# A change to a kernel

A Trainium2 kernel in raw Bass. Each change is traced through the code before it is run; then its result is given, and at the end why.

## The inputs

From the reference program:

~~~python
kernel_name = 'mk_pixart_seq_d1_seqx_r4_5fe24f'
~~~

The reference program's inputs, by name, type and shape:

~~~text
x: float32 [16, 256, 256]
cond_1024: float32 [16, 256]
ctx_1024: float32 [16, 256, 256]
L0_xcond_W_mod: float32 [256, 1536]
L0_xcond_b_mod: float32 [1536]
L0_xcond_W_qkv: float32 [256, 768]
L0_xcond_b_qkv: float32 [768]
L0_xcond_W_proj: float32 [256, 256]
L0_xcond_b_proj: float32 [256]
L0_xcond_W_qc: float32 [256, 256]
L0_xcond_b_qc: float32 [256]
L0_xcond_W_kvc: float32 [256, 512]
L0_xcond_b_kvc: float32 [512]
L0_xcond_W_cproj: float32 [256, 256]
L0_xcond_b_cproj: float32 [256]
L0_xcond_W_mlp1: float32 [256, 1024]
L0_xcond_b_mlp1: float32 [1024]
L0_xcond_W_mlp2: float32 [1024, 256]
L0_xcond_b_mlp2: float32 [256]
~~~

## The kernel

This version passes the check below. Parts that the changes do not touch are left out, as marked.

~~~python
import concourse.bass as bass
from concourse import mybir
from contextlib import ExitStack
fp32 = mybir.dt.float32
f32r = mybir.dt.float32r
ALU = mybir.AluOpType
ACT = mybir.ActivationFunctionType
AXIS = mybir.AxisListType
B, N, H, NH, MLP = 16, 256, 256, 16, 1024
HD = H // NH
CB = H // 128
NB = N // 128
FB = MLP // 128
PAIRS = NH // 2
EPS = 1e-6
SCALE = HD ** -0.5
HI, LO = 0, 1
NSCAN, NPV, NBANK = 2, 2, 2
FIRST, LAST = -1, B + 2
SP_PLAN = {
    "A": [("gate_a", 0, 1), ("gate_m", -3, 4), ("max_y1", -2, 8), ("x_in", 2, 9), ("k_x", 1, 10), ("q_y0", -1, 12),
          ("max_x0", 0, 13), ("q_x", 1, 15), ("q_y1", -1, 15)],
    "B": [("max_x1", 0, 0), ("c_in", 1, 1), ("max_y0", -1, 4), ("k_y", 0, 4), ("out", -3, 4)],
}
PE_PLAN = {
    "A": [("up0a", -3, 0), ("up1a", -3, 0), ("up0b", -3, 0), ("up1b", -3, 0), ("pv_x3", -1, 1), ("max_y1", -2, 1),
          ("v_xa", 0, 2), ("v_xb", 0, 2), ("T_x", 1, 3), ("up2a", -3, 3), ("up2b", -3, 5), ("out_xa", -1, 5),
          ("out_xb", -1, 5), ("k_xa", 1, 7), ("k_xb", 1, 7), ("up3a", -3, 7), ("up3b", -3, 7), ("pv_y0", -2, 7),
          ("T_y", -1, 8), ("max_x0", 0, 9), ("pv_y1", -2, 9), ("q_ya", -1, 9), ("q_yb", -1, 9), ("q_xa", 1, 12),
          ("q_xb", 1, 13), ("pv_y2", -2, 14)],
    "B": [("pv_y3", -2, 0), ("max_x1", 0, 0), ("v_ya", -1, 1), ("v_yb", -1, 1), ("down0a", -3, 1), ("down0b", -3, 3),
          ("T_c", 0, 3), ("out_ya", -2, 5), ("out_yb", -2, 5), ("pv_x0", 0, 5), ("k_ya", 0, 7), ("k_yb", 0, 7),
          ("max_y0", -1, 8), ("pv_x1", 0, 8), ("T_m", -2, 10), ("down1a", -3, 12), ("down1b", -3, 14),
          ("pv_x2", 0, 14)],
}
ACT_PLAN = {
    "A": [("up0", -3, 0), ("up1", -3, 0), ("max_y1", -2, 2), ("v_x", 0, 2), ("T_x", 1, 3), ("up2", -3, 5),
          ("k_x", 1, 6), ("up3", -3, 7), ("T_y", -1, 7), ("q_y", -1, 9), ("max_x0", 0, 9), ("q_x", 1, 13)],
    "B": [("max_x1", 0, 0), ("v_y", -1, 2), ("T_c", 0, 3), ("k_y", 0, 7), ("max_y0", -1, 8), ("T_m", -2, 12)],
}
DVE_PLAN = {
    "A": [("pt_x1", -1, 0), ("pn_x1", -1, 1), ("po_x1", -1, 3), ("stats_c", 0, 4), ("out_x", -1, 5),
          ("stats_y", -1, 5), ("norm_y", -1, 7), ("k_x", 1, 7), ("T_y", -1, 8), ("pt_y0", -2, 8), ("q_y", -1, 10),
          ("pn_y0", -2, 15), ("q_x", 1, 15), ("po_y0", -2, 15)],
    "B": [("pt_y1", -2, 1), ("pn_y1", -2, 1), ("po_y1", -2, 3), ("down0", -3, 3), ("T_c", 0, 4), ("out_y", -2, 5),
          ("stats_m", -2, 5), ("k_y", 0, 8), ("pt_x0", 0, 10), ("pn_x0", 0, 12), ("down1", -3, 13),
          ("stats_x", 2, 15), ("po_x0", 0, 15)],
}
POOL_PLAN = {
    "A": [("gate", -1, 0), ("norm_x", 1, 3), ("T_x", 1, 4), ("x2_bias", -3, 4), ("x_bias", 0, 5), ("root_y", -1, 15)],
    "B": [("norm_c", 0, 0), ("sum0", -3, 6), ("norm_m", -2, 6), ("T_m", -2, 10), ("sum1", -3, 11),
          ("x1_bias", -1, 13)],
}
BANKED = {"up0", "up1", "up2", "up3", "max_x0", "max_x1", "max_y0", "max_y1", "out_x", "out_y", "T_c", "T_y", "T_x",
          "T_m", "k_x", "q_x", "k_y", "q_y", "v_x", "v_y", "down0", "down1"}
HALVED = BANKED - {"T_c", "T_y", "T_x", "T_m", "max_x0", "max_x1", "max_y0", "max_y1"}
def within(b):
    return 0 <= b < B
def counts():
    use, scans, scores, groups, n = {}, {}, {}, {}, [0, 0, 0, 0]
    filled = []
    for t in range(FIRST, LAST + 1):
        for letter, scan, attend in (("A", ("x", t), ("y", t - 2)), ("B", ("y", t - 1), ("x", t))):
            if within(scan[1]):
                scans[scan] = n[1]
                n[1] += NH
            if within(attend[1]):
                scores[attend] = n[2]
                n[2] += NH
            for name, shift, _ in PE_PLAN[letter]:
                if not within(t + shift):
                    continue
                stage = name[:-1] if name[:-1] in HALVED else name
                if stage in BANKED and name[-1] != "b":
                    use[stage, t + shift] = n[0]
                    n[0] += 1
                if stage in BANKED and name[-1] != "a":
                    filled.append(use[stage, t + shift])
                if name[:2] == "pv":
                    assert n[3] == scores[name[3], t + shift] // 4 + int(name[4])
                    groups[name, t + shift] = n[3]
                    n[3] += 1
    assert filled == list(range(n[0]))
    return use, scans, scores, groups
USE, SCANS, SCORES, GROUPS = counts()
USER = {n: stage for stage, n in USE.items()}
def build(nc, x, ctx_in, cond, bias, rows_in, bv_rows, wm1, wm2, wqk, wvx, wqc, wkvc, wo, wup, wdown, out):
    def head_of(half, g, j):
        return (2 * (2 * half + g) + j // 2) + PAIRS * (j % 2)
    def wait(eng, sem, value):
        if value > 0:
            eng.wait_ge(sem, value)
    es = ExitStack()
    with es:
        def sb(name, shape, dt=fp32):
            return es.enter_context(nc.sbuf_tensor(name, shape, dt))
        def sem(name):
            return es.enter_context(nc.semaphore(name))
        def dram(name, shape, dt=fp32):
            return nc.dram_tensor(name, shape, dt, kind="Internal").ap()
        W = sb("W", [128, 2, 5120], f32r)
        def weight(start, blocks, cols):
            return [W[:, part, start:start + blocks * cols].rearrange("p (c n) -> p c n", c=blocks)
                    for part in (HI, LO)]
# ... lines 105 to 112 left out
        QS = {"x": [sb(f"QS_x{i}", [128, PAIRS, N], f32r) for i in range(2)],
              "y": [sb("QS_y", [128, PAIRS, N], f32r)] * 2}
        KS = {s: [sb(f"KS_{s}{i}", [128, PAIRS, N], f32r) for i in range(2)] for s in "xy"}
        SQ = {s: sb(f"SQ_{s}", [128, 2, 2, N], f32r) for s in "xy"}
        SK = sb("SK", [128, 2, 2, N], f32r)
        V = {s: sb(f"V_{s}", [128, NB, NH, 32]) for s in "xy"}
        P = sb("P", [128, 8, NB, N])
        xT = {k: sb(f"xT_{k}", [128, 2, CB, N], f32r) for k in "xyc"}
        xT["m"] = xT["y"]
        xn = {k: sb(f"xn_{k}", [128, NB, H]) for k in "xy"}
        xn["c"], xn["m"] = xn["x"], xn["y"]
        xm = sb("xm", [128, CB, N])
        HH = sb("HH", [128, FB, N])
        x_in = [sb(f"x_in{i}", [128, NB, H]) for i in range(2)]
        c_in = sb("c_in", [128, NB, H])
        x_bias = sb("x_bias", [128, NB, H])
        x1 = sb("x1", [128, NB, H])
        x1_bias = sb("x1_bias", [128, NB, H])
        x2 = sb("x2", [128, NB, H])
        x2_bias = sb("x2_bias", [128, NB, H])
        y = sb("y", [128, NB, H])
        PT = sb("PT", [128, 2, 8, 32])
        PN = sb("PN", [128, 8, 2, HD])
        OT = sb("OT", [128, 2, N])
        rsum = sb("rsum", [128, 2, 8])
        MX = {s: sb(f"MX_{s}", [128, 2, NB, 2, PAIRS // 2], f32r) for s in "xy"}
        MT = [sb(f"MT{i}", [PAIRS, N], f32r) for i in range(2)]
        stats = {k: sb(f"stats_{k}", [128, NB, 6]) for k in "xycm"}
        mv = {k: sb(f"mv_{k}", [128, NB, 2]) for k in "xycm"}
        var_eps = {k: sb(f"var_eps_{k}", [128, NB]) for k in "xycm"}
        rstd = {k: sb(f"rstd_{k}", [128, NB]) for k in "xycm"}
        minus_half = sb("minus_half", [128, NB])
        eps = sb("eps", [128, NB])
        ident = sb("ident", [128, 128])
        bias_cols = sb("bias_cols", [128, 28])
        bc_c = sb("bc_c", [128, H])
        gate_a = sb("gate_a", [128, 2, H])
        gate_m = sb("gate_m", [128, 2, H])
        silu = sb("silu", [128, 4, CB * B])
        mod_all = sb("mod_all", [128, B, 8])
        bv = sb("bv", [128, 2, 2, B])
        flat_P = P[:, :, :, :].rearrange("p a b c -> p (a b c)")
        raw_m1 = flat_P[:, 0:1024].rearrange("p (c n) -> p c n", c=CB)
        raw_m2 = flat_P[:, 1024:3072].rearrange("p (c n) -> p c n", c=CB)
        raw_qk = flat_P[:, 3072:4096]
        flat_V = V["y"][:, :, :, :].rearrange("p a h d -> p (a h d)")
        raw_v, raw_qc, raw_kvc = flat_V[:, 0:512], flat_V[:, 512:1024], flat_P[:, 0:1024]
        raw_up = HH[:, :, :].rearrange("p a b -> p (a b)")
        rows = HH[0:B, 0:5, :]
        d_gate = dram("d_gate", (B, 4 * H))
        d_c = dram("d_c", (1, H))
        scan_bank = [es.enter_context(nc.psum_tensor(f"scan{i}", [128, 512], fp32)) for i in range(NSCAN)]
        score_bank = [es.enter_context(nc.psum_tensor(f"score{i}", [128, 512], fp32)) for i in range(2)]
        pv_bank = [es.enter_context(nc.psum_tensor(f"pv{i}", [128, 512], fp32)) for i in range(NPV)]
        bank = [es.enter_context(nc.psum_tensor(f"bank{i}", [128, 512], fp32)) for i in range(NBANK)]
        s_ident = sem("s_ident")
        s_ones = sem("s_ones")
        s_cond = sem("s_cond")
# ... lines 171 to 185 left out
        s_x, s_c = [sem(f"s_x_in{i}") for i in range(2)], sem("s_c")
        s_gate_a, s_gate_m = sem("s_gate_a"), sem("s_gate_m")
        s_out = sem("s_out")
        s_load = {k: sem(f"s_load_{k}") for k in ("q_x", "k_x", "q_y0", "q_y1", "k_y")}
        s_row = {s: [sem(f"s_row_{s}{i}") for i in range(2)] for s in "xy"}
        s_full = sem("s_full")
        s_hi = {k: sem(f"s_hi_{k}") for k in ("T_y", "T_c", "q_x", "k_x", "q_y", "k_y")}
        s_lo = {k: sem(f"s_lo_{k}") for k in ("q_x", "k_x", "q_y", "k_y")}
        s_xm = {k: sem(f"s_xm_{k}") for k in "xm"}
        s_xT_hi = {k: sem(f"s_xT_hi_{k}") for k in "xm"}
        s_xT = {k: sem(f"s_xT_{k}") for k in "xycm"}
        s_V = {s: sem(f"s_V_{s}") for s in "xy"}
        s_MT = {s: [sem(f"s_MT_{s}{i}") for i in range(2)] for s in "xy"}
        s_HH = sem("s_HH")
# ... lines 200 to 202 left out
        s_stats = {k: sem(f"s_stats_{k}") for k in "xycm"}
        s_mv = {k: sem(f"s_mv_{k}") for k in "xycm"}
        s_ve = {k: sem(f"s_ve_{k}") for k in "xycm"}
        s_rstd = {k: sem(f"s_rstd_{k}") for k in "xycm"}
        s_xn = {k: sem(f"s_xn_{k}") for k in "xycm"}
# ... lines 208 to 213 left out
        MODC, QXC, KXC, QYC, KYC, MLPC = 0, 12, 14, 16, 18, 20
        PARTS = ((HI, HI), (HI, LO), (LO, HI))
        RAW = ((raw_qk, 0), (raw_v, 1024), (raw_qc, 1536), (raw_kvc, 2048), (raw_up, 3072))
        LOADS = 6 * 16
        def full(eng, name, b):
            n = USE[name, b]
            eng.wait_ge(s_full, n + 1)
            return bank[n % NBANK]
        def emptied(name, b):
            kind, s = name[:2], name[2:]
            if kind == "up":
                return s_HH, FB // 2 * b + int(s) + 1
            if kind == "ma":
                return s_MT[name[4]][int(name[5])], b + 1
            if kind == "do":
                return s_y[int(name[4])], b + 1
            return {"T_x": s_xm["x"], "T_m": s_xm["m"], "T_y": s_xT["y"], "T_c": s_xT["c"], "v_x": s_V["x"],
                    "v_y": s_V["y"], "out_x": s_x1, "out_y": s_x2, **s_lo}[name], b + 1
        def run(plan, letter, t, slot, tasks):
            for s in range(NH):
                slot(s)
                for name, shift, at in plan[letter]:
                    if at == s and within(t + shift):
                        tasks[name](t + shift)
        def half_index(s, b, half):
            return GROUPS[f"pv_{s}{2 * half}", b] // 2
        @block.sync
        def _(sp):
            sp.dma_start(x_in[0][:, :, :], x[0].rearrange("(a p) c -> p a c", p=128)).then_inc(s_x[0], 16)
            sp.dma_start(bias_cols[:, :], bias).then_inc(s_bias, 16)
            sp.dma_start(raw_qk, wqk).then_inc(s_raw[0], 16)
            sp.dma_start(raw_v, wvx).then_inc(s_raw[1], 16)
            sp.dma_start(raw_m2, wm2).then_inc(s_wm[1], 16)
            sp.dma_start(rows, rows_in).then_inc(s_rows, 16)
            for i, s in enumerate("xy"):
                sp.dma_start(w_out[s][:, :, :], wo[i]).then_inc(s_wout, 16)
            sp.dma_start(bv[:, :, :, :], bv_rows).then_inc(s_wout, 16)
            sp.dma_start(c_in[:, :, :], ctx_in[0].rearrange("(a p) c -> p a c", p=128)).then_inc(s_c, 16)
            sp.dma_start(raw_qc, wqc).then_inc(s_raw[2], 16)
            sp.wait_ge(s_mod, 1)
            sp.dma_start(raw_kvc, wkvc).then_inc(s_raw[3], 16)
            def stack(which, s, b):
                src, dst, parts = {"q": (SQ[s], QS[s][b % 2], (HI, HI, LO)), "k": (SK, KS[s][b % 2], (HI, LO, HI))}[which]
                sp.wait_ge(s_hi[f"{which}_{s}"], b + 1)
                if b >= 2:
                    sp.wait_ge(s_score_full, SCORES[s, b - 2] + NH)
# ... lines 260 to 267 left out
            def half_stack(half, b):
                if half == 0:
                    sp.wait_ge(s_hi["q_y"], b + 1)
                if b >= 1:
                    sp.wait_ge(s_score_full, SCORES["y", b - 1] + PAIRS * (half + 1))
                for c, part in enumerate((HI, HI, LO)):
                    if half == 0 and part == LO:
                        sp.wait_ge(s_lo["q_y"], b + 1)
                    for par in range(2):
                        row = 64 * par + HD * c
                        sp.dma_start(QS["y"][b % 2][row:row + HD, 4 * half:4 * half + 4, :].bitcast(fp32),
                                     SQ["y"][64 * half:64 * half + 64, part, par, :].bitcast(fp32))\
                            .then_inc(s_load[f"q_y{half}"], 16)
            def maxima(s, half, b):
                sp.wait_ge(s_MT[s][half], b + 1)
                sp.dma_start(QS[s][b % 2][3 * HD:3 * HD + 65:64, 4 * half:4 * half + 4, :].bitcast(fp32),
                             MT[half][:, :].bitcast(fp32)).then_inc(s_row[s][half], 16)
            def load_gate_a(b):
                if b > 0:
                    sp.wait_ge(s_gated, b)
                    sp.wait_ge(s_x_bias, b)
                sp.dma_start(gate_a[:, :, :], d_gate[b:b + 1, 0:2 * H].rearrange("a (k n) -> a k n", k=2)
                             .to_broadcast([128, 2, H])).then_inc(s_gate_a, 16)
            def load_gate_m(b):
                if b > 0:
                    sp.wait_ge(s_y[1], b)
                    sp.wait_ge(s_x2_bias, b)
                sp.dma_start(gate_m[:, :, :], d_gate[b:b + 1, 2 * H:4 * H].rearrange("a (k n) -> a k n", k=2)
                             .to_broadcast([128, 2, H])).then_inc(s_gate_m, 16)
            def load_x(b):
                if b == 0:
                    return
                if b >= 2:
                    sp.wait_ge(s_x_bias, b - 1)
                    sp.wait_ge(s_xn["x"], b - 1)
                sp.dma_start(x_in[b % 2][:, :, :], x[b].rearrange("(a p) c -> p a c", p=128)).then_inc(s_x[b % 2], 16)
            def load_c(b):
                if b == 0:
                    return
                sp.wait_ge(s_xn["c"], b)
                sp.dma_start(c_in[:, :, :], ctx_in[b].rearrange("(a p) c -> p a c", p=128)).then_inc(s_c, 16)
            def store(b):
                for a in range(NB):
                    sp.wait_ge(s_sum[a], b + 1)
                sp.dma_start(out[b].rearrange("(a p) c -> p a c", p=128), y[:, :, :]).then_inc(s_out, 16)
            tasks = {
                **{f"max_{s}{h}": lambda b, s=s, h=h: maxima(s, h, b) for s in "xy" for h in range(2)},
                "k_x": lambda b: stack("k", "x", b),
                "q_x": lambda b: stack("q", "x", b),
                "k_y": lambda b: stack("k", "y", b),
                "q_y0": lambda b: half_stack(0, b),
                "q_y1": lambda b: half_stack(1, b),
                "gate_a": load_gate_a, "gate_m": load_gate_m, "x_in": load_x, "c_in": load_c, "out": store,
            }
            for t in range(FIRST, LAST + 1):
                if t == 0:
                    sp.dma_start(w_down[:, :, :], wdown).then_inc(s_wdown, 16)
                    sp.wait_ge(s_rowsC, 2)
                    sp.dma_start(d_gate.rearrange("b (k n) -> b k n", k=4), rows[:, 0:4, :]).then_inc(s_gateD, 16)
                    sp.dma_start(d_c.rearrange("a (k n) -> a k n", k=1), rows[0:1, 4:5, :]).then_inc(s_gateD, 16)
                    sp.wait_ge(s_gateD, 32)
                    sp.dma_start(raw_up, wup).then_inc(s_raw[4], 16)
                if t == 1:
                    sp.dma_start(bc_c[:, :], d_c.to_broadcast([128, H])).then_inc(s_bc, 16)
                run(SP_PLAN, "A", t, lambda s: None, tasks)
                run(SP_PLAN, "B", t, lambda s: None, tasks)
            sp.wait_ge(s_out, 16 * B)
        @block.gpsimd
        def _(pool):
            nc.gpsimd.memset(eps[:, :], EPS)
            nc.gpsimd.memset(minus_half[:, :], -0.5).then_inc(s_ones, 1)
            nc.gpsimd.memset(ident[:, :], 0.0).then_inc(s_ones, 1)
            pool.wait_ge(s_ones, 2)
            nc.gpsimd.affine_select(out=ident[:, :], in_=ident[:, :], compare_op=ALU.not_equal, fill=1.0, base=0,
                                    pattern=[[-1, 128]], channel_multiplier=1).then_inc(s_ident, 1)
            nc.gpsimd.memset(KS["x"][0][:, :, :].bitcast(fp32), 1.0).then_inc(s_ones, 1)
            def root(k, b):
                pool.wait_ge(s_mv[k], b + 1)
                nc.gpsimd.tensor_tensor(var_eps[k][:, :], mv[k][:, :, 1], eps[:, :], ALU.add).then_inc(s_ve[k], 1)
                pool.wait_ge(s_ve[k], b + 1)
                nc.gpsimd.tensor_tensor(rstd[k][:, :], var_eps[k][:, :], minus_half[:, :],
                                        ALU.pow).then_inc(s_rstd[k], 1)
            def norm(k, src, b):
                root(k, b)
                pool.wait_ge(s_rstd[k], b + 1)
                if k == "x":
                    wait(pool, s_hi["T_c"], b - 1)
                if k == "c":
                    pool.wait_ge(s_xm["x"], min(b + 2, B))
                if k == "m":
                    pool.wait_ge(s_hi["T_y"], min(b + 2, B))
                for a in range(NB):
                    last = nc.gpsimd.tensor_scalar(xn[k][:, a, :], src[:, a, :], mv[k][:, a, 0:1], rstd[k][:, a:a + 1],
                                                   ALU.subtract, ALU.mult)
                last.then_inc(s_xn[k], 1)
            def split(k, b):
                pool.wait_ge(s_xm[k], b + 1)
                if k == "x":
                    wait(pool, s_V["x"], b)
                else:
                    pool.wait_ge(s_lo["q_y"], min(b + 2, B))
                nc.gpsimd.tensor_copy(xT[k][:, HI, :, :], xm[:, :, :]).then_inc(s_xT_hi[k], 1)
                pool.wait_ge(s_xT_hi[k], b + 1)
                nc.gpsimd.tensor_tensor(xT[k][:, LO, :, :], xm[:, :, :], xT[k][:, HI, :, :].bitcast(fp32),
                                        ALU.subtract).then_inc(s_xT[k], 1)
            def gate(b):
                if b == 0:
                    pool.wait_ge(s_wout, 16 * 3)
                pool.wait_ge(s_gate_a, 16 * (b + 1))
                wait(pool, s_x1, b)
                nc.gpsimd.tensor_tensor(w_gated[:, :, :], w_out["x"][:, :, :],
                                        gate_a[:, 0:1, :].to_broadcast([128, 2, H]), ALU.mult).then_inc(s_gated, 1)
            def biased_x(b):
                pool.wait_ge(s_gate_a, 16 * (b + 1))
                pool.wait_ge(s_x[b % 2], 16 * (b // 2 + 1))
                wait(pool, s_x1, b)
                nc.gpsimd.tensor_tensor(x_bias[:, :, :], x_in[b % 2][:, :, :],
                                        gate_a[:, 1:2, :].to_broadcast([128, NB, H]), ALU.add).then_inc(s_x_bias, 1)
            def biased_x1(b):
                if b == 0:
                    pool.wait_ge(s_bc, 16)
                pool.wait_ge(s_x1, b + 1)
                wait(pool, s_x2, b)
                nc.gpsimd.tensor_tensor(x1_bias[:, :, :], x1[:, :, :],
                                        bc_c[:, :].unsqueeze(1).to_broadcast([128, NB, H]),
                                        ALU.add).then_inc(s_x1_bias, 1)
            def biased_x2(b):
                pool.wait_ge(s_gate_m, 16 * (b + 1))
                pool.wait_ge(s_x2, b + 1)
                for a in range(NB):
                    wait(pool, s_sum[a], b)
                nc.gpsimd.tensor_tensor(x2_bias[:, :, :], x2[:, :, :],
                                        gate_m[:, 1:2, :].to_broadcast([128, NB, H]), ALU.add).then_inc(s_x2_bias, 1)
            def total(a, b):
                pool.wait_ge(s_y[a], b + 1)
                pool.wait_ge(s_x2_bias, b + 1)
                nc.gpsimd.tensor_tensor(y[:, a, :], y[:, a, :], x2_bias[:, a, :], ALU.add).then_inc(s_sum[a], 1)
            tasks = {
                "norm_x": lambda b: norm("x", x_in[b % 2], b),
                "root_y": lambda b: root("y", b),
                "norm_c": lambda b: norm("c", c_in, b),
                "norm_m": lambda b: norm("m", x2, b),
                "T_x": lambda b: split("x", b),
                "T_m": lambda b: split("m", b),
                "gate": gate, "x_bias": biased_x, "x1_bias": biased_x1, "x2_bias": biased_x2,
                "sum0": lambda b: total(0, b), "sum1": lambda b: total(1, b),
            }
            for t in range(FIRST, LAST + 1):
                run(POOL_PLAN, "A", t, lambda s: None, tasks)
                run(POOL_PLAN, "B", t, lambda s: None, tasks)
                if t == -1:
                    nc.gpsimd.memset(V["x"][:, :, :, :], 1.0).then_inc(s_ones, 1)
                    nc.gpsimd.memset(KS["x"][1][:, :, :].bitcast(fp32), 1.0)
                    pool.wait_ge(s_wlo, 3)
                    nc.gpsimd.memset(V["y"][:, :, :, :], 1.0)
                    for i in range(2):
# ... lines 424 to 426 left out
        def _(pe):
            def modulation(part, to, blocks, raw):
                for k, blk in enumerate(blocks):
                    for c in range(CB):
                        last = nc.tensor.matmul(to[:, k * B:(k + 1) * B], raw[:, c, blk * 128:(blk + 1) * 128],
                                                silu[:, 3, c * B:(c + 1) * B], start=(c == 0), stop=(c == CB - 1))
                last.then_inc(s_mod, 1)
# ... lines 434 to 445 left out
            def take(name, b):
                n = USE[name, b]
                if n >= NBANK:
                    pe.wait_ge(*emptied(*USER[n - NBANK]))
                return bank[n % NBANK]
            def transposes(name, k, b):
                pe.wait_ge(s_xn[k], b + 1)
                to = take(name, b)
                for c in range(CB):
                    for a in range(NB):
                        last = nc.tensor.transpose(to[:, c * N + a * 128:c * N + (a + 1) * 128],
                                                   xn[k][:, a, c * 128:(c + 1) * 128], ident[:, :])
                last.then_inc(s_full, 1)
            def halves(name, f):
                def first(b):
                    f(b, 0, take(name, b))
                def second(b):
                    f(b, 1, bank[USE[name, b] % NBANK]).then_inc(s_full, 1)
                return {name + "a": first, name + "b": second}
            def columns(w, k, blk, b, i, to):
                pe.wait_ge(s_xT[k], b + 1)
                n = 0
                for c in range(CB):
                    for p, q in PARTS:
                        last = nc.tensor.matmul(to[:, i * N:(i + 1) * N],
                                                w[p][:, c, (blk + i) * 128:(blk + i + 1) * 128],
                                                xT[k][:, q, c, :], start=(n == 0), stop=(n == 3 * CB - 1))
                        n += 1
                return last
# ... lines 475 to 482 left out
            def maxima(s, half, b):
                pe.wait_ge(s_scan_done, SCANS[s, b] + PAIRS * (half + 1))
                to = take(f"max_{s}{half}", b)
                for a in range(NB):
                    last = nc.tensor.transpose(to[0:PAIRS, a * 128:(a + 1) * 128],
                                               MX[s][:, half, a, :, :].rearrange("p b c -> p (b c)").bitcast(fp32),
                                               ident[:, :])
                last.then_inc(s_full, 1)
# ... lines 491 to 507 left out
            def weighted(s, grp, b):
                half, g = divmod(grp, 2)
                pe.wait_ge(s_exp, SCORES[s, b] + 4 * grp + 4)
                if grp == 0:
                    pe.wait_ge(s_V[s], b + 1)
                if g == 0:
                    wait(pe, s_pt, half_index(s, b, half) - NPV + 1)
                for kb in range(NB):
                    for j in range(4):
                        last = nc.tensor.matmul(
                            pv_bank[half % NPV][32 * j:32 * j + 32, g * N:(g + 1) * N],
                            V[s][:, kb, head_of(half, g, j), :],
                            P[:, (4 * grp + j) % 8, kb, :], start=(kb == 0), stop=(kb == NB - 1))
                last.then_inc(s_pv, 1)
            tasks = {
                **{f"pv_{s}{g}": lambda b, s=s, g=g: weighted(s, g, b) for s in "xy" for g in range(4)},
                **{f"max_{s}{h}": lambda b, s=s, h=h: maxima(s, h, b) for s in "xy" for h in range(2)},
                **{f"T_{k}": lambda b, k=k: transposes(f"T_{k}", k, b) for k in "xycm"},
                **halves("up0", lambda b, i, to: columns(w_up, "m", 0, b, i, to)),
                **halves("up1", lambda b, i, to: columns(w_up, "m", 2, b, i, to)),
                **halves("up2", lambda b, i, to: columns(w_up, "m", 4, b, i, to)),
                **halves("up3", lambda b, i, to: columns(w_up, "m", 6, b, i, to)),
                **halves("q_x", lambda b, i, to: columns(w_qk, "x", 0, b, i, to)),
                **halves("k_x", lambda b, i, to: columns(w_qk, "x", 2, b, i, to)),
# ... lines 532 to 594 left out
        def _(act):
            act.dma_start(silu[:, 0, :], cond).then_inc(s_cond, 16)
            act.dma_start(raw_m1, wm1).then_inc(s_wm[0], 16)
            act.wait_ge(s_cond, 16)
            nc.scalar.activation(silu[:, 1, :], silu[:, 0, :], ACT.Exp, scale=-1.0).then_inc(s_exp0, 1)
            def split_weight(i):
                src, start = RAW[i]
                act.wait_ge(s_raw[i], 16)
                dst = W[:, HI, start:start + src.shape[1]]
                nc.scalar.activation(dst, src, ACT.Copy).then_inc(s_whi, 1)
            def copied(name, k, b):
                if k == "y":
                    wait(act, s_HH, FB // 2 * (b - 1))
                else:
                    wait(act, s_V["y"], b)
                src = full(act, name, b)
                nc.scalar.activation(xT[k][:, HI, :, :].rearrange("p c n -> p (c n)"), src[:, :],
                                     ACT.Copy).then_inc(s_hi[name], 1)
            def modulated(name, k, col, b):
                if k == "x":
                    wait(act, s_xT["m"], b - 3)
                else:
                    act.wait_ge(s_xT["x"], min(b + 4, B))
                src = full(act, name, b)
                for c in range(CB):
                    last = nc.scalar.activation(xm[:, c, :], src[:, c * N:(c + 1) * N], ACT.Identity,
                                                bias=mod_all[:, b, col + c:col + c + 1],
                                                scale=mod_all[:, b, col + 2 + c:col + 3 + c])
                last.then_inc(s_xm[k], 1)
            def projected(name, dst, col, b):
                if name == "k_x":
                    wait(act, s_load["k_y"], LOADS * (b - 1))
                if name == "k_y":
                    act.wait_ge(s_load["k_x"], LOADS * min(b + 2, B))
                if name == "q_x":
                    wait(act, s_load["q_x"], LOADS * b)
                if name == "q_y":
                    wait(act, s_load["q_y0"], LOADS * b)
                    wait(act, s_load["q_y1"], LOADS * b)
                src = full(act, name, b)
                for i in range(2):
                    last = nc.scalar.activation(dst[:, HI, i, :], src[:, i * N:(i + 1) * N], ACT.Identity,
                                                bias=bias_cols[:, col + i:col + i + 1])
                last.then_inc(s_hi[name], 1)
            def up(u, b):
                src = full(act, f"up{u}", b)
                for i in range(2):
                    col = MLPC + 2 * u + i
                    last = nc.scalar.activation(HH[:, 2 * u + i, :], src[:, i * N:(i + 1) * N],
                                                ACT.Gelu_apprx_tanh, bias=bias_cols[:, col:col + 1])
                last.then_inc(s_HH, 1)
            def values(s, b):
                if b == 0:
                    act.wait_ge(s_ones, 4 if s == "x" else 5)
                if b > 0:
                    act.wait_ge(s_pv, GROUPS[f"pv_{s}3", b - 1] + 1)
                src = full(act, f"v_{s}", b)
                nc.scalar.activation(V[s][:, :, :, 0:HD],
                                     src[:, :].rearrange("p (a h d) -> p a h d", a=NB, d=HD), ACT.Copy)\
                    .then_inc(s_V[s], 1)
            def maxima(s, half, b):
                if s == "x":
                    wait(act, s_row["y"][half], 16 * (b - 1))
                else:
                    act.wait_ge(s_row["x"][half], 16 * min(b + 2, B))
                src = full(act, f"max_{s}{half}", b)
                nc.scalar.activation(MT[half][:, :], src[0:PAIRS, 0:N], ACT.Copy).then_inc(s_MT[s][half], 1)
            tasks = {
                **{f"up{u}": lambda b, u=u: up(u, b) for u in range(4)},
                **{f"max_{s}{h}": lambda b, s=s, h=h: maxima(s, h, b) for s in "xy" for h in range(2)},
                "T_y": lambda b: copied("T_y", "y", b),
                "T_c": lambda b: copied("T_c", "c", b),
                "T_x": lambda b: modulated("T_x", "x", 0, b),
                "T_m": lambda b: modulated("T_m", "m", 4, b),
                "q_y": lambda b: projected("q_y", SQ["y"], QYC, b),
                "k_y": lambda b: projected("k_y", SK, KYC, b),
                "q_x": lambda b: projected("q_x", SQ["x"], QXC, b),
                "k_x": lambda b: projected("k_x", SK, KXC, b),
# ... lines 673 to 705 left out
        def _(dve):
            def stats_of(k, src, b):
                if k == "x":
                    dve.wait_ge(s_x[b % 2], 16 * (b // 2 + 1))
                if k == "c":
                    dve.wait_ge(s_c, 16 * (b + 1))
                if k == "y":
                    dve.wait_ge(s_x1, b + 1)
                if k == "m":
                    dve.wait_ge(s_x2, b + 1)
                wait(dve, s_xn[k], b)
                for a in range(NB):
                    last = nc.vector.bn_stats(stats[k][:, a, :], src[:, a, :])
                last.then_inc(s_stats[k], 1)
                dve.wait_ge(s_stats[k], b + 1)
                for a in range(NB):
                    last = nc.vector.bn_aggr(mv[k][:, a, :], stats[k][:, a, :])
                last.then_inc(s_mv[k], 1)
            def norm_y(b):
                dve.wait_ge(s_rstd["y"], b + 1)
                wait(dve, s_xm["m"], b - 1)
                for a in range(NB):
                    last = nc.vector.tensor_scalar(xn["y"][:, a, :], x1[:, a, :], mv["y"][:, a, 0:1],
                                                   rstd["y"][:, a:a + 1], ALU.subtract, ALU.mult)
                last.then_inc(s_xn["y"], 1)
            def split_copied(name, k, b):
                src = full(dve, name, b)
                dve.wait_ge(s_hi[name], b + 1)
                nc.vector.tensor_tensor(xT[k][:, LO, :, :].rearrange("p c n -> p (c n)"), src[:, :],
                                        xT[k][:, HI, :, :].rearrange("p c n -> p (c n)").bitcast(fp32),
                                        ALU.subtract).then_inc(s_xT[k], 1)
            def projected(name, dst, col, b):
                src = full(dve, name, b)
                dve.wait_ge(s_hi[name], b + 1)
                for i in range(2):
                    last = nc.vector.scalar_tensor_tensor(
                        out=dst[:, LO, i, :], in0=src[:, i * N:(i + 1) * N], scalar=bias_cols[:, col + i:col + i + 1],
                        in1=dst[:, HI, i, :].bitcast(fp32), op0=ALU.add, op1=ALU.subtract)
                last.then_inc(s_lo[name], 1)
            def turned(s, half, b):
                m = half_index(s, b, half)
                dve.wait_ge(s_pv, 2 * m + 2)
                nc.vector.transpose(PT[:, :, :, :].rearrange("p a b c -> p (a b c)"), pv_bank[half % NPV][:, :])\
                    .then_inc(s_pt, 1)
# ... lines 750 to 780 left out
            def down(a, b):
                if a == 0:
                    wait(dve, s_out, 16 * b)
                    dve.wait_ge(s_gate_m, 16 * (b + 1))
                src = full(dve, f"down{a}", b)
                nc.vector.tensor_tensor(y[:, a, :], src[:, 0:H], gate_m[:, 0, :], ALU.mult).then_inc(s_y[a], 1)
            tasks = {
                **{f"{n}_{s}{h}": lambda b, f=f, s=s, h=h: f(s, h, b) for n, f in
# ... lines 789 to 791 left out
                "norm_y": norm_y,
                "stats_x": lambda b: stats_of("x", x_in[b % 2], b),
                "stats_y": lambda b: stats_of("y", x1, b),
                "stats_c": lambda b: stats_of("c", c_in, b),
                "stats_m": lambda b: stats_of("m", x2, b),
                "T_y": lambda b: split_copied("T_y", "y", b),
                "T_c": lambda b: split_copied("T_c", "c", b),
                "q_y": lambda b: projected("q_y", SQ["y"], QYC, b),
                "k_y": lambda b: projected("k_y", SK, KYC, b),
                "q_x": lambda b: projected("q_x", SQ["x"], QXC, b),
                "k_x": lambda b: projected("k_x", SK, KXC, b),
                "down0": lambda b: down(0, b),
                "down1": lambda b: down(1, b),
# ... lines 805 to 818 left out
            def split_weight(i):
                src, start = RAW[i]
                cols = slice(start, start + src.shape[1])
                dve.wait_ge(s_whi, i + 1)
                nc.vector.tensor_tensor(W[:, LO, cols], src,
                                        W[:, HI, cols].bitcast(fp32), ALU.subtract).then_inc(s_wlo, 1)
# ... lines 825 to 863 left out
def kernel(**inputs):
# ... lines 865 to 867 left out
    def of(name):
        return np.asarray(inputs["L0_xcond_" + name], dtype=np.float32)
    def folded(w):
        return w.reshape(-1, 128, w.shape[-1]).transpose(1, 0, 2)
    def by_channel(w):
        return w.reshape(*w.shape[:-1], 2, PAIRS, HD).swapaxes(-1, -2).reshape(w.shape)
    def by_half(w):
        return w.reshape(*w.shape[:-1], 2, 2, PAIRS // 2, HD).swapaxes(-1, -2).reshape(w.shape)
    def by_tile(rows):
        out = np.zeros((128, 2, rows.shape[-1]), np.float32)
        for half in range(2):
# ... lines 879 to 886 left out
                           by_channel(b_kvc[:H]), of("b_mlp1")]).reshape(-1, 128).T
    rows = np.stack([b_mod[2 * H:3 * H], of("b_proj"), b_mod[5 * H:], of("b_mlp2"), of("b_cproj")])
    bv = np.stack([by_tile(b_qkv[2 * H:, None])[:, :, 0], by_tile(b_kvc[H:, None])[:, :, 0]], axis=1)
    laid = {
        "x": np.asarray(inputs["x"]),
        "ctx": np.asarray(inputs["ctx_1024"]),
        "cond": np.asarray(inputs["cond_1024"]).T.reshape(CB, 128, B).transpose(1, 0, 2).reshape(128, CB * B),
        "bias": cols,
        "rows": np.broadcast_to(rows, (B, 5, H)),
        "bv": np.broadcast_to(bv[:, :, :, None], (128, 2, 2, B)),
        "wm1": folded(W_mod[:, :2 * H]),
        "wm2": folded(W_mod[:, 2 * H:]),
        "wqk": folded(np.concatenate([by_channel(W_qkv[:, :H]), by_channel(W_qkv[:, H:2 * H])], axis=1)).reshape(128, -1),
# ... lines 900 to 902 left out
        "wo": np.stack([by_tile(of("W_proj")), by_tile(of("W_cproj"))]),
# ... lines 904 to 908 left out
    for name, a in laid.items():
        a = np.ascontiguousarray(a, dtype=np.float32)
        arrays["in_" + name] = a
        args.append(nc.dram_tensor("in_" + name, a.shape, mybir.dt.from_np(a.dtype), kind="ExternalInput").ap())
    args.append(nc.dram_tensor("out_x", (B, N, H), fp32, kind="ExternalOutput").ap())
# ... lines 914 to 917 left out
~~~

## The check

Each version is built for the chip and then run in the instruction-level simulator with its race detector on. The run must end, and the outputs must be finite and agree with the reference within bounds. A version can fail by a data race, a semaphore race, a deadlock, NaN or inf, wrong values, a read of memory that it has not written, or a refusal by the build. The simulator fills memory that was never written with NaN and refuses most reads of bytes that still belong to an earlier tile.

## Change 1, to the kernel above

~~~diff
--- before.py
+++ after.py
@@ -18,9 +18,9 @@
 NSCAN, NPV, NBANK = 2, 2, 2
 FIRST, LAST = -1, B + 2
 SP_PLAN = {
-    "A": [("gate_a", 0, 1), ("gate_m", -3, 4), ("max_y1", -2, 8), ("x_in", 2, 9), ("k_x", 1, 10), ("q_y0", -1, 12),
-          ("max_x0", 0, 13), ("q_x", 1, 15), ("q_y1", -1, 15)],
-    "B": [("max_x1", 0, 0), ("c_in", 1, 1), ("max_y0", -1, 4), ("k_y", 0, 4), ("out", -3, 4)],
+    "A": [("gate_a", 0, 1), ("gate_m", -3, 4), ("max_y1", -2, 8), ("x_in", 2, 9), ("k_x", 1, 10), ("st_c", 0, 11), ("q_y0", -1, 12),
+          ("max_x0", 0, 13), ("mr_c", 0, 14), ("q_x", 1, 15), ("q_y1", -1, 15)],
+    "B": [("max_x1", 0, 0), ("c_in", 1, 1), ("max_y0", -1, 4), ("k_y", 0, 4), ("out", -3, 4), ("cT_in", 1, 9)],
 }
 PE_PLAN = {
     "A": [("up0a", -3, 0), ("up1a", -3, 0), ("up0b", -3, 0), ("up1b", -3, 0), ("pv_x3", -1, 1), ("max_y1", -2, 1),
@@ -29,31 +29,31 @@
           ("T_y", -1, 8), ("max_x0", 0, 9), ("pv_y1", -2, 9), ("q_ya", -1, 9), ("q_yb", -1, 9), ("q_xa", 1, 12),
           ("q_xb", 1, 13), ("pv_y2", -2, 14)],
     "B": [("pv_y3", -2, 0), ("max_x1", 0, 0), ("v_ya", -1, 1), ("v_yb", -1, 1), ("down0a", -3, 1), ("down0b", -3, 3),
-          ("T_c", 0, 3), ("out_ya", -2, 5), ("out_yb", -2, 5), ("pv_x0", 0, 5), ("k_ya", 0, 7), ("k_yb", 0, 7),
+          ("out_ya", -2, 5), ("out_yb", -2, 5), ("pv_x0", 0, 5), ("k_ya", 0, 7), ("k_yb", 0, 7),
           ("max_y0", -1, 8), ("pv_x1", 0, 8), ("T_m", -2, 10), ("down1a", -3, 12), ("down1b", -3, 14),
           ("pv_x2", 0, 14)],
 }
 ACT_PLAN = {
     "A": [("up0", -3, 0), ("up1", -3, 0), ("max_y1", -2, 2), ("v_x", 0, 2), ("T_x", 1, 3), ("up2", -3, 5),
           ("k_x", 1, 6), ("up3", -3, 7), ("T_y", -1, 7), ("q_y", -1, 9), ("max_x0", 0, 9), ("q_x", 1, 13)],
-    "B": [("max_x1", 0, 0), ("v_y", -1, 2), ("T_c", 0, 3), ("k_y", 0, 7), ("max_y0", -1, 8), ("T_m", -2, 12)],
+    "B": [("max_x1", 0, 0), ("v_y", -1, 2), ("k_y", 0, 7), ("max_y0", -1, 8), ("T_m", -2, 12)],
 }
 DVE_PLAN = {
     "A": [("pt_x1", -1, 0), ("pn_x1", -1, 1), ("po_x1", -1, 3), ("stats_c", 0, 4), ("out_x", -1, 5),
           ("stats_y", -1, 5), ("norm_y", -1, 7), ("k_x", 1, 7), ("T_y", -1, 8), ("pt_y0", -2, 8), ("q_y", -1, 10),
           ("pn_y0", -2, 15), ("q_x", 1, 15), ("po_y0", -2, 15)],
-    "B": [("pt_y1", -2, 1), ("pn_y1", -2, 1), ("po_y1", -2, 3), ("down0", -3, 3), ("T_c", 0, 4), ("out_y", -2, 5),
+    "B": [("pt_y1", -2, 1), ("pn_y1", -2, 1), ("po_y1", -2, 3), ("down0", -3, 3), ("out_y", -2, 5),
           ("stats_m", -2, 5), ("k_y", 0, 8), ("pt_x0", 0, 10), ("pn_x0", 0, 12), ("down1", -3, 13),
           ("stats_x", 2, 15), ("po_x0", 0, 15)],
 }
 POOL_PLAN = {
-    "A": [("gate", -1, 0), ("norm_x", 1, 3), ("T_x", 1, 4), ("x2_bias", -3, 4), ("x_bias", 0, 5), ("root_y", -1, 15)],
-    "B": [("norm_c", 0, 0), ("sum0", -3, 6), ("norm_m", -2, 6), ("T_m", -2, 10), ("sum1", -3, 11),
+    "A": [("gate", -1, 0), ("norm_x", 1, 3), ("T_x", 1, 4), ("x2_bias", -3, 4), ("x_bias", 0, 5), ("root_y", -1, 15), ("root_c", 0, 15)],
+    "B": [("norm_c", 0, 0), ("T_c", 0, 3), ("sum0", -3, 6), ("norm_m", -2, 6), ("T_m", -2, 10), ("sum1", -3, 11),
           ("x1_bias", -1, 13)],
 }
-BANKED = {"up0", "up1", "up2", "up3", "max_x0", "max_x1", "max_y0", "max_y1", "out_x", "out_y", "T_c", "T_y", "T_x",
+BANKED = {"up0", "up1", "up2", "up3", "max_x0", "max_x1", "max_y0", "max_y1", "out_x", "out_y", "T_y", "T_x",
           "T_m", "k_x", "q_x", "k_y", "q_y", "v_x", "v_y", "down0", "down1"}
-HALVED = BANKED - {"T_c", "T_y", "T_x", "T_m", "max_x0", "max_x1", "max_y0", "max_y1"}
+HALVED = BANKED - {"T_y", "T_x", "T_m", "max_x0", "max_x1", "max_y0", "max_y1"}
 def within(b):
     return 0 <= b < B
 def counts():
@@ -84,7 +84,7 @@
     return use, scans, scores, groups
 USE, SCANS, SCORES, GROUPS = counts()
 USER = {n: stage for stage, n in USE.items()}
-def build(nc, x, ctx_in, cond, bias, rows_in, bv_rows, wm1, wm2, wqk, wvx, wqc, wkvc, wo, wup, wdown, out):
+def build(nc, x, ctx_in, ctxT_in, cond, bias, rows_in, bv_rows, wm1, wm2, wqk, wvx, wqc, wkvc, wo, wup, wdown, out):
     def head_of(half, g, j):
         return (2 * (2 * half + g) + j // 2) + PAIRS * (j % 2)
     def wait(eng, sem, value):
@@ -120,8 +120,11 @@
         xT = {k: sb(f"xT_{k}", [128, 2, CB, N], f32r) for k in "xyc"}
         xT["m"] = xT["y"]
         xn = {k: sb(f"xn_{k}", [128, NB, H]) for k in "xy"}
-        xn["c"], xn["m"] = xn["x"], xn["y"]
+        xn["m"] = xn["y"]
+        cT = sb("cT", [128, CB, N])
+        ST = sb("ST", [128, 2, NB])
         xm = sb("xm", [128, CB, N])
+        MR = xm[:, :, :].rearrange("p c n -> p (c n)")
         HH = sb("HH", [128, FB, N])
         x_in = [sb(f"x_in{i}", [128, NB, H]) for i in range(2)]
         c_in = sb("c_in", [128, NB, H])
@@ -148,9 +151,10 @@
         bc_c = sb("bc_c", [128, H])
         gate_a = sb("gate_a", [128, 2, H])
         gate_m = sb("gate_m", [128, 2, H])
-        silu = sb("silu", [128, 4, CB * B])
+        flat_O = OT[:, :, :].rearrange("p a n -> p (a n)")
+        silu = flat_O[:, 0:4 * CB * B].rearrange("p (k n) -> p k n", k=4)
         mod_all = sb("mod_all", [128, B, 8])
-        bv = sb("bv", [128, 2, 2, B])
+        bv = flat_O[:, 4 * CB * B:4 * CB * B + 4 * B].rearrange("p (s h n) -> p s h n", s=2, h=2)
         flat_P = P[:, :, :, :].rearrange("p a b c -> p (a b c)")
         raw_m1 = flat_P[:, 0:1024].rearrange("p (c n) -> p c n", c=CB)
         raw_m2 = flat_P[:, 1024:3072].rearrange("p (c n) -> p c n", c=CB)
@@ -161,6 +165,7 @@
         rows = HH[0:B, 0:5, :]
         d_gate = dram("d_gate", (B, 4 * H))
         d_c = dram("d_c", (1, H))
+        d_st = dram("d_st", (2, 128 * 2 * NB))
         scan_bank = [es.enter_context(nc.psum_tensor(f"scan{i}", [128, 512], fp32)) for i in range(NSCAN)]
         score_bank = [es.enter_context(nc.psum_tensor(f"score{i}", [128, 512], fp32)) for i in range(2)]
         pv_bank = [es.enter_context(nc.psum_tensor(f"pv{i}", [128, 512], fp32)) for i in range(NPV)]
@@ -189,6 +194,7 @@
         s_load = {k: sem(f"s_load_{k}") for k in ("q_x", "k_x", "q_y0", "q_y1", "k_y")}
         s_row = {s: [sem(f"s_row_{s}{i}") for i in range(2)] for s in "xy"}
         s_full = sem("s_full")
+        s_cT, s_st, s_mr, s_mean, s_centred = sem("s_cT"), sem("s_st"), sem("s_mr"), sem("s_mean"), sem("s_centred")
         s_hi = {k: sem(f"s_hi_{k}") for k in ("T_y", "T_c", "q_x", "k_x", "q_y", "k_y")}
         s_lo = {k: sem(f"s_lo_{k}") for k in ("q_x", "k_x", "q_y", "k_y")}
         s_xm = {k: sem(f"s_xm_{k}") for k in "xm"}
@@ -227,7 +233,7 @@
                 return s_MT[name[4]][int(name[5])], b + 1
             if kind == "do":
                 return s_y[int(name[4])], b + 1
-            return {"T_x": s_xm["x"], "T_m": s_xm["m"], "T_y": s_xT["y"], "T_c": s_xT["c"], "v_x": s_V["x"],
+            return {"T_x": s_xm["x"], "T_m": s_xm["m"], "T_y": s_xT["y"], "v_x": s_V["x"],
                     "v_y": s_V["y"], "out_x": s_x1, "out_y": s_x2, **s_lo}[name], b + 1
         def run(plan, letter, t, slot, tasks):
             for s in range(NH):
@@ -249,6 +255,7 @@
                 sp.dma_start(w_out[s][:, :, :], wo[i]).then_inc(s_wout, 16)
             sp.dma_start(bv[:, :, :, :], bv_rows).then_inc(s_wout, 16)
             sp.dma_start(c_in[:, :, :], ctx_in[0].rearrange("(a p) c -> p a c", p=128)).then_inc(s_c, 16)
+            sp.dma_start(cT[:, :, :], ctxT_in[0]).then_inc(s_cT, 16)
             sp.dma_start(raw_qc, wqc).then_inc(s_raw[2], 16)
             sp.wait_ge(s_mod, 1)
             sp.dma_start(raw_kvc, wkvc).then_inc(s_raw[3], 16)
@@ -304,8 +311,21 @@
             def load_c(b):
                 if b == 0:
                     return
-                sp.wait_ge(s_xn["c"], b)
+                sp.wait_ge(s_stats["c"], b)
                 sp.dma_start(c_in[:, :, :], ctx_in[b].rearrange("(a p) c -> p a c", p=128)).then_inc(s_c, 16)
+            def load_cT(b):
+                sp.wait_ge(s_xT["c"], b)
+                sp.dma_start(cT[:, :, :], ctxT_in[b]).then_inc(s_cT, 16)
+            def store_st(b):
+                sp.wait_ge(s_rstd["c"], b + 1)
+                sp.wait_ge(s_mean, b + 1)
+                sp.dma_start(d_st[b % 2:b % 2 + 1, :].rearrange("o (p k) -> (o p) k", p=128),
+                             ST[:, :, :].rearrange("p k a -> p (k a)")).then_inc(s_st, 16)
+            def load_mr(b):
+                sp.wait_ge(s_st, 16 * (b + 1))
+                sp.wait_ge(s_xT["x"], min(b + 2, B))
+                wait(sp, s_xT["m"], b - 2)
+                sp.dma_start(MR[:, :], d_st[b % 2:b % 2 + 1, :].to_broadcast([128, 128 * 2 * NB])).then_inc(s_mr, 16)
             def store(b):
                 for a in range(NB):
                     sp.wait_ge(s_sum[a], b + 1)
@@ -318,6 +338,7 @@
                 "q_y0": lambda b: half_stack(0, b),
                 "q_y1": lambda b: half_stack(1, b),
                 "gate_a": load_gate_a, "gate_m": load_gate_m, "x_in": load_x, "c_in": load_c, "out": store,
+                "cT_in": load_cT, "st_c": store_st, "mr_c": load_mr,
             }
             for t in range(FIRST, LAST + 1):
                 if t == 0:
@@ -343,23 +364,42 @@
             nc.gpsimd.memset(KS["x"][0][:, :, :].bitcast(fp32), 1.0).then_inc(s_ones, 1)
             def root(k, b):
                 pool.wait_ge(s_mv[k], b + 1)
+                if k == "c":
+                    wait(pool, s_st, 16 * b)
+                    nc.gpsimd.tensor_copy(ST[:, 0, :], mv["c"][:, :, 0]).then_inc(s_mean, 1)
                 nc.gpsimd.tensor_tensor(var_eps[k][:, :], mv[k][:, :, 1], eps[:, :], ALU.add).then_inc(s_ve[k], 1)
                 pool.wait_ge(s_ve[k], b + 1)
-                nc.gpsimd.tensor_tensor(rstd[k][:, :], var_eps[k][:, :], minus_half[:, :],
+                to = ST[:, 1, :] if k == "c" else rstd[k][:, :]
+                nc.gpsimd.tensor_tensor(to, var_eps[k][:, :], minus_half[:, :],
                                         ALU.pow).then_inc(s_rstd[k], 1)
             def norm(k, src, b):
                 root(k, b)
                 pool.wait_ge(s_rstd[k], b + 1)
                 if k == "x":
-                    wait(pool, s_hi["T_c"], b - 1)
-                if k == "c":
-                    pool.wait_ge(s_xm["x"], min(b + 2, B))
+                    wait(pool, s_xm["x"], b)
                 if k == "m":
                     pool.wait_ge(s_hi["T_y"], min(b + 2, B))
                 for a in range(NB):
                     last = nc.gpsimd.tensor_scalar(xn[k][:, a, :], src[:, a, :], mv[k][:, a, 0:1], rstd[k][:, a:a + 1],
                                                    ALU.subtract, ALU.mult)
                 last.then_inc(s_xn[k], 1)
+            def norm_c(b):
+                pool.wait_ge(s_mr, 16 * (b + 1))
+                pool.wait_ge(s_cT, 16 * (b + 1))
+                rows = MR[:, :].rearrange("q (p k a) -> q k a p", k=2, a=NB)
+                t = cT[:, :, :].rearrange("q c (a p) -> q c a p", a=NB)
+                nc.gpsimd.tensor_tensor(t, t, rows[:, 0:1, :, :].to_broadcast([128, CB, NB, 128]),
+                                        ALU.subtract).then_inc(s_centred, 1)
+                pool.wait_ge(s_centred, b + 1)
+                nc.gpsimd.tensor_tensor(t, t, rows[:, 1:2, :, :].to_broadcast([128, CB, NB, 128]),
+                                        ALU.mult).then_inc(s_xn["c"], 1)
+            def split_c(b):
+                pool.wait_ge(s_xn["c"], b + 1)
+                wait(pool, s_V["y"], b)
+                nc.gpsimd.tensor_copy(xT["c"][:, HI, :, :], cT[:, :, :]).then_inc(s_hi["T_c"], 1)
+                pool.wait_ge(s_hi["T_c"], b + 1)
+                nc.gpsimd.tensor_tensor(xT["c"][:, LO, :, :], cT[:, :, :], xT["c"][:, HI, :, :].bitcast(fp32),
+                                        ALU.subtract).then_inc(s_xT["c"], 1)
             def split(k, b):
                 pool.wait_ge(s_xm[k], b + 1)
                 if k == "x":
@@ -405,7 +445,9 @@
             tasks = {
                 "norm_x": lambda b: norm("x", x_in[b % 2], b),
                 "root_y": lambda b: root("y", b),
-                "norm_c": lambda b: norm("c", c_in, b),
+                "root_c": lambda b: root("c", b),
+                "norm_c": norm_c,
+                "T_c": split_c,
                 "norm_m": lambda b: norm("m", x2, b),
                 "T_x": lambda b: split("x", b),
                 "T_m": lambda b: split("m", b),
@@ -522,7 +564,7 @@
             tasks = {
                 **{f"pv_{s}{g}": lambda b, s=s, g=g: weighted(s, g, b) for s in "xy" for g in range(4)},
                 **{f"max_{s}{h}": lambda b, s=s, h=h: maxima(s, h, b) for s in "xy" for h in range(2)},
-                **{f"T_{k}": lambda b, k=k: transposes(f"T_{k}", k, b) for k in "xycm"},
+                **{f"T_{k}": lambda b, k=k: transposes(f"T_{k}", k, b) for k in "xym"},
                 **halves("up0", lambda b, i, to: columns(w_up, "m", 0, b, i, to)),
                 **halves("up1", lambda b, i, to: columns(w_up, "m", 2, b, i, to)),
                 **halves("up2", lambda b, i, to: columns(w_up, "m", 4, b, i, to)),
@@ -603,10 +645,7 @@
                 dst = W[:, HI, start:start + src.shape[1]]
                 nc.scalar.activation(dst, src, ACT.Copy).then_inc(s_whi, 1)
             def copied(name, k, b):
-                if k == "y":
-                    wait(act, s_HH, FB // 2 * (b - 1))
-                else:
-                    wait(act, s_V["y"], b)
+                wait(act, s_HH, FB // 2 * (b - 1))
                 src = full(act, name, b)
                 nc.scalar.activation(xT[k][:, HI, :, :].rearrange("p c n -> p (c n)"), src[:, :],
                                      ACT.Copy).then_inc(s_hi[name], 1)
@@ -615,6 +654,7 @@
                     wait(act, s_xT["m"], b - 3)
                 else:
                     act.wait_ge(s_xT["x"], min(b + 4, B))
+                    act.wait_ge(s_xn["c"], min(b + 3, B))
                 src = full(act, name, b)
                 for c in range(CB):
                     last = nc.scalar.activation(xm[:, c, :], src[:, c * N:(c + 1) * N], ACT.Identity,
@@ -663,7 +703,6 @@
                 **{f"up{u}": lambda b, u=u: up(u, b) for u in range(4)},
                 **{f"max_{s}{h}": lambda b, s=s, h=h: maxima(s, h, b) for s in "xy" for h in range(2)},
                 "T_y": lambda b: copied("T_y", "y", b),
-                "T_c": lambda b: copied("T_c", "c", b),
                 "T_x": lambda b: modulated("T_x", "x", 0, b),
                 "T_m": lambda b: modulated("T_m", "m", 4, b),
                 "q_y": lambda b: projected("q_y", SQ["y"], QYC, b),
@@ -713,7 +752,11 @@
                     dve.wait_ge(s_x1, b + 1)
                 if k == "m":
                     dve.wait_ge(s_x2, b + 1)
-                wait(dve, s_xn[k], b)
+                if k == "c":
+                    wait(dve, s_mean, b)
+                    wait(dve, s_ve["c"], b)
+                else:
+                    wait(dve, s_xn[k], b)
                 for a in range(NB):
                     last = nc.vector.bn_stats(stats[k][:, a, :], src[:, a, :])
                 last.then_inc(s_stats[k], 1)
@@ -795,7 +838,6 @@
                 "stats_c": lambda b: stats_of("c", c_in, b),
                 "stats_m": lambda b: stats_of("m", x2, b),
                 "T_y": lambda b: split_copied("T_y", "y", b),
-                "T_c": lambda b: split_copied("T_c", "c", b),
                 "q_y": lambda b: projected("q_y", SQ["y"], QYC, b),
                 "k_y": lambda b: projected("k_y", SK, KYC, b),
                 "q_x": lambda b: projected("q_x", SQ["x"], QXC, b),
@@ -890,6 +932,7 @@
     laid = {
         "x": np.asarray(inputs["x"]),
         "ctx": np.asarray(inputs["ctx_1024"]),
+        "ctxT": np.asarray(inputs["ctx_1024"]).reshape(B, N, CB, 128).transpose(0, 3, 2, 1),
         "cond": np.asarray(inputs["cond_1024"]).T.reshape(CB, 128, B).transpose(1, 0, 2).reshape(128, CB * B),
         "bias": cols,
         "rows": np.broadcast_to(rows, (B, 5, H)),
~~~

### Trace

**1. The hunks in order.**
- SP_PLAN: adds `("st_c", 0, 11)` and `("mr_c", 0, 14)` to A, and `("cT_in", 1, 9)` to B.
- PE, ACT and DVE plans: T_c goes from all three. POOL_PLAN gains `root_c` (A, 15) and `T_c` (B, 3). BANKED and HALVED lose T_c.
- Buffers: `xn["c"]` goes; new are `cT` [128,2,256] and `ST` [128,2,2]. MR views `xm`; `silu` and `bv` become views of OT. DRAM `d_st` (2, 512) is new.
- Semaphores: s_cT, s_st, s_mr, s_mean, s_centred. `emptied` loses T_c.
- SP: a prologue load of cT; load_c now waits on s_stats; load_cT, store_st and load_mr are new.
- Pool: root gets a "c" branch, norm_x's wait changes, norm_c is rewritten, split_c is new.
- ACT: `copied` serves only T_y; `modulated` for m waits on s_xn["c"]. DVE: stats_c waits on s_mean and s_ve.
- Host: `ctxT` is laid out.

**2. Banks.** Does dropping T_c leave a wait behind? USE is recomputed from PE_PLAN and BANKED, and `take` waits through `USER[n - NBANK]`. T_c leaves the plan, BANKED and `emptied` together. `counts` still asserts the fill order. Closed.

**3. Layouts.** `ctxT` reshaped (16,256,2,128) and transposed (0,3,2,1) is (16,128,2,256): channel in the partition, then block, then token, as cT expects. ST goes out as p-major rows of (k a), four floats per p, 512 in all. MR is read as `"q (p k a) -> q k a p"`, the same order. Row k=0 is the mean and k=1 is rstd, as root writes `ST[:, 0, :]` and `ST[:, 1, :]`. The Pool operands are [128,2,2,128] in SBUF, a partition and three free dims. Nothing wrong here.

**4. MR sharing xm.** Can a load of MR meet a use of xm? At b=0, t=0, load_mr waits s_xT["x"] >= 2, so T_x(0) and T_x(1) have been read. At b=8 it waits s_xT["x"] >= 10 and s_xT["m"] >= 6; T_m(5) was the T_m of t=7. At b=15 it waits s_xT["x"] >= 16 and s_xT["m"] >= 13; T_m(12) itself waited s_xn["c"] >= 15, which covers norm_c(14).

The other direction: T_x(2) at t=1 writes xm after norm_c(0) read it. The waits on s_xT["m"] are empty there. T_x(2) follows norm_x(2) on Pool, however, and Pool passed `pool.wait_ge(s_xn["c"], b + 1)` in split_c(0) before it. That wait carries the order. T_m(0) at t=2 waits s_xn["c"] >= 3, thus norm_c(2). T_m(15) waits 16. Closed.

**5. The statistics path.** root("c", b) waits s_mv and `wait(pool, s_st, 16 * b)`, so ST is not rewritten before its store. The power waits s_ve. stats_c(b) waits s_mean and s_ve at b, the two readers of mv. load_c(b) waits s_stats at b, after bn_stats read c_in. store_st waits both s_rstd and s_mean. load_mr waits s_st >= 16(b+1), and store(b) follows root_c(b), which waited s_st >= 16b. Slot b%2 of d_st is rewritten two trips later, when norm_c(b-2) has consumed s_mr and root_c(b) comes after it on Pool. Closed.

**6. Progress.** SP stops at A slot 11 until Pool reaches root_c at A slot 15. Does Pool need an SP task behind slot 11 of the same trip? Pool's A tasks need gate_a (slot 1), gate_m (slot 4), x_in and other work of earlier trips, v_x and T_x through ACT slot 3, stats_c from DVE slot 4, and out_x and stats_y from DVE slot 5. None names q_y0, max_x0, q_x or q_y1 of this trip. No cycle shows in the printed lines; the bodies of `slot` are left out.

**7. xT["c"] and xn["x"].** split_c(b) waits s_V["y"] >= b. v_y(b-1) is at PE B slot 1 of t=b, after k_y(b-1) of the trip before, so both readers are done. norm_x(b) waits s_xm["x"] >= b, after the transposes that read xn["x"]. Closed.

**8. Loads of cT.** How often is batch 0 loaded? The prologue issues `sp.dma_start(cT[:, :, :], ctxT_in[0]).then_inc(s_cT, 16)`. The plan has `("cT_in", 1, 9)` and FIRST is -1, so in B of t=-1 `within(0)` holds and load_cT(0) runs. load_c opens with `if b == 0: return`; load_cT has no such line. Its only wait is `sp.wait_ge(s_xT["c"], b)` with b=0, already true. So a second DMA writes all of cT and adds 16 to s_cT again.

Does anything order it behind the first? The only waiter on s_cT is Pool's norm_c, first at t=0. Between the two, SP waits on other semaphores, such as s_mod; none of the printed waits depends on the first cT load finishing. Both come from SP. The Trainium skill's DMA page states that two DMAs through the same engine and queue are not ordered in their writes, and that only the completion semaphore orders them. The two writes to the same bytes are unordered.

**9. What the extra count does later.**

| Load | issued | s_cT when complete |
|---|---|---|
| prologue | before t=-1 | 16 |
| load_cT(0) | t=-1, B 9 | 32 |
| load_cT(1) | t=0, B 9 | 48 |
| load_cT(15) | t=14, B 9 | 272 |

norm_c(0) waits 16, half of what is in flight; the increments of either DMA can fill it, so by s_cT alone it may rewrite cT in place while the second load still lands. norm_c(1) waits 32, which both loads of batch 0 supply. load_cT(1) is issued earlier on SP than load_mr(1), but issue is not completion. So norm_c(1) has no wait that covers load_cT(1), and reads and writes cT against that DMA. At b=15 the wait of 256 is again one load short.

**10. silu and bv in OT.** They take 128 + 64 = 192 of 512 floats, disjoint from each other. The lines that last read bv and those that first write OT are left out (gates, returned among them), so this stays open. The SBUF growth is 2048 + 16 - 512 - 256 = 1296 bytes; the total cannot be formed with lines 105 to 112 left out.

**11. Weighing.** The double load of batch 0 is certain on every schedule and is met first, at t=-1: two DMA writes to cT with no wait between. The shared count on s_cT, which lets a wait be met by the wrong load, follows at t=0, and, by s_cT alone, norm_c(1) against load_cT(1) at t=1. The semaphore fault is the near alternative, since both loads raise one semaphore. By s_cT alone, even if the detector took the two loads as one ordered queue, the later access to cT is still unordered. The forecast is a data race on cT.

Verdict before the run: it fails with a data race (chance of passing: 4 in 100).

### Result

The version failed with a data race.

~~~text
RaceCondition: Single-core race (core 0)
WRITE(cT) without proper synchronization with prior op WRITE(cT) that updates s_cT to 16, but this WRITE only waited on s_cT >= 0. Both are SDMA packets (numbered per (queue, engine) ring, over the whole run, in the order their producers registered them): prior is packets on HWDGE queue of SP (qSPDynamicHW) engines 0,1,2,3,4,5,6,7,8,9,10,11,12,13,14,15 (#10 on engine 0); current is packets on HWDGE queue of SP (qSPDynamicHW) engines 0,1,2,3,4,5,6,7,8,9,10,11,12,13,14,15 (#26 on engine 0): same ring (engine 0), but no packet from #10 up to (not including) #26 carries DMB or WB, and a bit on the [cut]
Prior Instruction I-62 :  SP DMACopy out=[dt.float32@cT_set:[[512, 128], [1, 512]]] in=[dt.float32@in_ctxT_set:[[512, 128], [1, 512]]] queue=qSPDynamicHW mode=Copy oob_is_err=True cce_op=AluOpType.bypass single_packet=False ant_dge_precooked=True  update:S[s_cT]+=16
Current Instruction I-84 :  SP DMACopy wait:S[s_xT_c]>=0 out=[dt.float32@cT_set:[[512, 128], [1, 512]]] in=[dt.float32@in_ctxT_set:[[512, 128], [1, 512]]] queue=qSPDynamicHW mode=Copy oob_is_err=True cce_op=AluOpType.bypass single_packet=False ant_dge_precooked=True  update:S[s_cT]+=16
~~~

## Trying a fix

Step 8 found it. I-62 is the prologue load raising s_cT to 16; I-84 is load_cT(0), waiting only s_xT_c>=0. Packets #10 and #26 share a ring, unordered; the cut tail is not needed. Skipping batch 0 also corrects step 9's counts.

~~~diff
--- before.py
+++ after.py
@@ -315,4 +315,6 @@
                 sp.dma_start(c_in[:, :, :], ctx_in[b].rearrange("(a p) c -> p a c", p=128)).then_inc(s_c, 16)
             def load_cT(b):
+                if b == 0:
+                    return
                 sp.wait_ge(s_xT["c"], b)
                 sp.dma_start(cT[:, :, :], ctxT_in[b]).then_inc(s_cT, 16)
~~~

Only the prologue now loads batch 0, so load b completes at 16(b+1), exactly norm_c's wait, and 256 covers batch 15. Each later load waits for split_c of the previous batch through s_xT["c"]. No space or new wait is added. The first race may have hidden another: the left-out readers of silu and bv, now in OT, or the new bank order. The printed waits look closed, which outweighs that. Chance of passing: 85 in 100.

The patched version passed the check.

The run confirms that one load of batch 0 is enough and that nothing behind the first race fails the check; the patched version was not run on a chip. The patch cures the fault: the duplicate DMA is gone, the scheduled loads of later batches stay, and no overlap or part of the change is given up. Dropping the prologue load and keeping `load_cT(0)` is another place to mend, not run.

## Why change 1 failed

The deciding rule is from the Trainium skill's DMA page: two DMAs on one engine and queue are not ordered in their writes; a wait on the first one's completion semaphore orders them.

Before the change there was no cT. The context was loaded into c_in, and `load_c` skips batch 0, which the prologue loads.

Whether a chip would be harmed is not settled. Both loads carry the same bytes. By s_cT alone, the second may land during or after norm_c(0)'s in-place update, and the surplus 16 lets norm_c(1) pass before load_cT(1) has landed (not run). But norm_c also waits on s_mr, raised by a load that SP issues later. The increments of that load land on each DMA engine only after the earlier writes of that engine, so where the loads use the same engines they may keep a chip from harm.

The trace in hindsight. Step 8 decided the case, and it holds. The counts of step 9 hold too; its later accesses were not reported, since the run ended at the first race. Its statement that norm_c(1) has no wait that covers load_cT(1) is sure only for s_cT, since it did not weigh the wait on s_mr.

Step 6 rested partly on the left-out `slot`, and step 10 on left-out users of bv and OT. The patched version passes with both unchanged, so the check finds no deadlock and no race there; that settles nothing about the chip. The second fault in step 9, the surplus count on s_cT, is gone from the patched version by the same two lines.

To carry over. When a buffer gets both a prologue load and a scheduled load task, run the plan from its first trip and check that the first batch is loaded once. Count the increments against the consumer's `16 * (b + 1)`.
